# A change to a kernel

A Trainium2 kernel in raw Bass. Each change is traced through the code before it is run; then its result is given, and at the end why.

## The inputs

From the reference program:

~~~python
kernel_name = 'mk_adj_resnorm_d4_adj_256_e5f05c'
~~~

The reference program's inputs, by name, type and shape:

~~~text
x: float32 [128, 64, 256]
adj: float32 [64, 64]
L0_gnn_W1: float32 [256, 128]
L0_gnn_b1: float32 [128]
L0_gnn_W2: float32 [128, 256]
L0_gnn_b2: float32 [256]
L1_gnn_W1: float32 [512, 256]
L1_gnn_b1: float32 [512]
L1_gnn_g1: float32 [512]
L1_gnn_be1: float32 [512]
L1_gnn_W2: float32 [256, 512]
L1_gnn_b2: float32 [256]
L1_gnn_g2: float32 [256]
L1_gnn_be2: float32 [256]
L2_gnn_W_lin: float32 [256, 256]
L2_gnn_W_val: float32 [256, 256]
L2_gnn_a: float32 [4, 64]
L2_gnn_W_out: float32 [256, 256]
L2_gnn_src: int32 [512]
L2_gnn_dst: int32 [512]
L3_gnn_Wg0: float32 [256, 256]
L3_gnn_bg0: float32 [256]
L3_gnn_Wg1: float32 [256, 256]
L3_gnn_bg1: float32 [256]
L3_gnn_Wih: float32 [4, 1024, 256]
L3_gnn_Whh: float32 [4, 1024, 256]
L3_gnn_bih: float32 [4, 1024]
L3_gnn_bhh: float32 [4, 1024]
~~~

## The kernel

This version passes the check below. Parts that the changes do not touch are left out, as marked.

~~~python
from contextlib import ExitStack, contextmanager
import concourse.bass as bass
from concourse import mybir
F32 = mybir.dt.float32
BF16 = mybir.dt.bfloat16
F16 = mybir.dt.float16
I32 = mybir.dt.int32
ALU = mybir.AluOpType
ACT = mybir.ActivationFunctionType
AX = mybir.AxisListType.X
P = 128
N = 64
D = 256
# ... lines 14 to 20 left out
class Chain:
    def __init__(self, eng, sem, entries):
        self.eng, self.sem, self.entries, self.n, self.turns = eng, sem, entries, 0, 0
    def go(self, ins):
        ins.then_inc(self.sem, 1)
        self.n += 1
    def link(self, ins):
        self.go(ins)
        self.eng.wait_ge(self.sem, self.turns + self.n)
    @contextmanager
    def loop(self, count, per_turn, start=0):
        at, outer = self.n, self.turns
        self.eng.sem_inc(self.entries, 1)
        with self.eng.Fori(start, start + count) as i:
            self.turns = outer + (i - start) * per_turn
            yield i
            assert self.n - at == per_turn, (self.n - at, per_turn)
        self.n, self.turns = at + count * per_turn, outer
TABLES = dict(eye=N, not_eye=N, below=N, first=N, from_first=N, tie=N, sub=N, sup=N, same=LEVELS * N,
# ... lines 40 to 46 left out
def constant_tables():
# ... lines 48 to 50 left out
    parts = dict(eye=p == c, not_eye=p != c, below=p > c + 1, first=p == c + 1, from_first=p > c,
# ... lines 52 to 57 left out
class Mem:
    def __init__(self, nc, ctx):
        self.nc, self.ctx = nc, ctx
        self.ps = ctx.enter_context(nc.psum_tensor("ps", [P, 8 * 512], F32))
    def sb(self, name, shape, dt=F32):
        return self.ctx.enter_context(self.nc.sbuf_tensor(name, shape, dt))
    def sem(self, name):
        return self.ctx.enter_context(self.nc.semaphore(name))
def scope(nc, ctx):
    held = []
    def sb(name, shape, dt=F32):
        return ctx.enter_context(nc.sbuf_tensor(name, shape, dt))
    def sem(name):
        held.append(ctx.enter_context(nc.semaphore(name)))
        return held[-1]
# ... lines 73 to 78 left out
    sem.clear = clear
    return sb, sem
def spectral_basis(nc, m, io):
    with ExitStack() as ctx:
        sb, sem = scope(nc, ctx)
        at, width = table_slices()
        tab = sb("tab", [N, width])
        T = {k: tab[:, a:b] for k, (a, b) in at.items()}
        eye = T["eye"]
        adj2 = sb("adj2", [N, 2, N])
        ones = sb("ones", [N, P])
# ... lines 90 to 96 stand in the diff
        heads, rhos, pick = sb("heads", [N, LEVELS]), sb("rhos", [N, LEVELS]), sb("pick", [N, LEVELS, N])
        big = [sb(f"big{i}", [N, N]) for i in range(14)]
        dup = sb("dup", [N, 2 * P])
        ps = m.ps
        tables_in = sem("tables_in")
        adj_in = sem("adj_in")
        bd_zero = sem("bd_zero")
        bd_adj_in = sem("bd_adj_in")
# ... lines 105 to 113 stand in the diff
        reflectors = N - 2
        def c(i, w=1):
            return col[:, i:i + w]
        with nc.Block() as block:
            @block.sync
            def _(sp):
                sp.dma_start(tab[:, :], io["tables"]).then_inc(tables_in, 16)
                sp.dma_start(adj2[:, 0, :], io["adj"]).then_inc(adj_in, 16)
                sp.dma_start(adj2[:, 1, :], io["adj_t"]).then_inc(adj_in, 16)
                sp.wait_ge(tables_in, 16)
                sp.wait_ge(adj_in, 32)
                load_weights(m, io, sp)
                sp.wait_ge(bd_zero, 1)
                for h in range(2):
                    sp.dma_start(m.bd_adj[h * N:(h + 1) * N, h * N:(h + 1) * N], io["adj_t"]).then_inc(bd_adj_in, 16)
                sp.wait_ge(bd_adj_in, 32)
            @block.gpsimd
            def _(pool):
                pool.memset(m.bd_adj[:, :], 0.0).then_inc(bd_zero, 1)
                pool.wait_ge(tables_in, 16)
                pool.wait_ge(adj_in, 32)
                load_rows(m, io, pool)
                pool.memset(m.bd_u[:, :], 0.0).then_inc(bd_zero, 1)
                pool.memset(m.bd_ut[:, :], 0.0).then_inc(bd_zero, 1)
                pool.memset(m.bd_hat[:, :], 0.0).then_inc(bd_zero, 1)
            @block.scalar
# ... lines 140 to 148 stand in the diff
                    act.wait_ge(sq2_in, l * 2 + 2)
                    act.activation(c(59), c(58), ACT.Sqrt).then_inc(sq2_out, 1)
            @block.tensor
            def _(pe):
                pe.wait_ge(tables_in, 16)
# ... lines 154 to 171 stand in the diff
                    mm = pe.matmul(ps[0:N, 512 + l:513 + l], T["same"][:, l * N:(l + 1) * N], heads[:, l:l + 1],
                                   start=True, stop=True)
                mm.then_inc(turn_out, 1)
                with pe.Fori(0, LEVELS) as l:
                    pe.wait_ge(turn_in, l * 4 + 3)
                    pe.matmul(ps[:, 512:512 + 2 * N], ones[:, :], W4[:, 0:2 * N], start=True, stop=True)\
                        .then_inc(turn_out, 1)
                    pe.wait_ge(turn_in, l * 4 + 4)
                    pe.matmul(ps[:, 1024:1024 + 3 * N], ones[:, :], W4[:, N:4 * N], start=True, stop=True)\
                        .then_inc(turn_out, 1)
                    pe.wait_ge(turn_in, l * 4 + 5)
                    pe.sem_inc(pe_turns, 1)
                    pe.matmul(ps[0:N, 0:N], big[8][:, :], eye, start=True, stop=True)
                    pe.matmul(ps[0:N, 512:512 + N], big[9][:, :], eye, start=True, stop=True).then_inc(turn_out, 1)
                    pe.wait_ge(turn_in, l * 4 + 6)
                    pe.sem_inc(pe_turns, 1)
# ... lines 188 to 190 left out
                pe.matmul(ps[0:N, 0:N], vt[:, :], eye, start=True, stop=True).then_inc(turn_out, 1)
                pe.wait_ge(turn_in, 4 * LEVELS + 4)
                pe.matmul(ps[:, 512:512 + N], dup[:, 0:P], big[0][:, :], start=True, stop=True)
                pe.matmul(ps[:, 1024:1024 + N], dup[:, P:2 * P], mat[:, N:2 * N], start=True, stop=True)\
                    .then_inc(turn_out, 1)
            @block.vector
            def _(dve):
                ch = Chain(dve, dve_step, dve_turns)
                link, go = ch.link, ch.go
                tt, ts, stt = dve.tensor_tensor, dve.tensor_scalar, dve.scalar_tensor_tensor
                A = mat[:, 0:N]
                dve.wait_ge(tables_in, 16)
                dve.wait_ge(adj_in, 32)
                link(dve.memset(ones[:, :], 1.0))
                link(dve.memset(col[:, :], 0.0))
                link(dve.tensor_reduce(c(0), adj2[:, :, :], mybir.AxisListType.XY, ALU.add))
                link(tt(big[0][:, :], adj2[:, 0, :], eye, ALU.mult))
                link(dve.tensor_reduce(c(1), big[0][:, :], AX, ALU.add))
                link(tt(c(2), c(0), c(1), ALU.subtract))
                link(ts(c(3), c(2), 1.0, None, ALU.add))
                link(dve.tensor_copy(c(0), c(2)))
                link(ts(c(1), c(2), 0.0, None, ALU.is_gt))
                ts(c(2), c(2), 1e-30, None, ALU.max).then_inc(sqrt_in, 1)
                dve.wait_ge(sqrt_out, 1)
                link(dve.reciprocal(c(4, 2), c(4, 2)))
                link(tt(c(4), c(4), c(1), ALU.mult))
                link(tt(big[1][:, :], adj2[:, 0, :], adj2[:, 1, :], ALU.add))
                link(ts(big[2][:, :], eye, c(0), None, ALU.mult))
                link(stt(big[1][:, :], big[1][:, :], -0.5, big[2][:, :], ALU.mult, ALU.add))
                link(tt(big[3][:, :], adj2[:, 0, :], eye, ALU.add))
                for h in range(2):
                    link(ts(dup[:, h * N:(h + 1) * N], big[1][:, :], c(4), None, ALU.mult))
                link(ts(dup[:, P:P + N], big[3][:, :], c(5), None, ALU.mult))
                dve.tensor_copy(dup[:, P + N:2 * P], dup[:, P:P + N]).then_inc(turn_in, 1)
                dve.wait_ge(turn_out, 1)
                link(ts(A, ps[0:N, 0:N], c(4), None, ALU.mult))
                link(dve.tensor_copy(mat[:, N:2 * N], eye))
                link(dve.tensor_copy(mat[:, 2 * N:3 * N], eye))
                dve.wait_ge(bd_zero, 4)
                link(ts(m.bd_hat[0:N, 0:N], ps[0:N, 512:512 + N], c(5), None, ALU.mult))
# ... lines 231 to 275 stand in the diff
                link(dve.tensor_reduce(c(0), big[0][:, :], AX, ALU.add))
                link(dve.tensor_reduce(c(1), big[1][:, :], AX, ALU.add))
                link(dve.tensor_reduce(c(3), big[2][:, :], AX, ALU.add))
                link(stt(c(2), c(1), -1.0, c(1), ALU.mult, ALU.max))
                link(stt(c(3), c(3), -1.0, c(3), ALU.mult, ALU.max))
                link(tt(c(0), c(0), c(2), ALU.subtract))
                link(tt(c(0), c(0), c(3), ALU.subtract))
                link(ts(c(4), c(1), 0.0, None, ALU.is_ge))
                link(ts(c(4), c(4), 2.0, -1.0, ALU.mult, ALU.add))
                link(tt(heads[:, :], T["headcol"], c(2).broadcast_to([N, LEVELS]), ALU.mult))
                ts(signs[:, :], eye, c(4), None, ALU.mult).then_inc(turn_in, 1)
# ... lines 287 to 289 left out
                link(tt(pick[:, :, :], T["head"].rearrange("p (l n) -> p l n", n=N),
                        sgn_row[:, None, :].broadcast_to([N, LEVELS, N]), ALU.mult))
                link(tt(pick[:, :, :], T["last"].rearrange("p (l n) -> p l n", n=N), pick[:, :, :], ALU.add))
                link(dve.tensor_copy(vt[:, :], eye))
                d, rho, z, abs_z, abs_d, nd, w, zr, mass = (c(i) for i in (0, 8, 28, 29, 30, 31, 32, 33, 34))
                largest, tol, gap, top, ntop, total, hi, half, value = (c(i) for i in range(35, 44))
                neg, right, start, both, shift, mu, own, s0, s1 = (c(i) for i in range(44, 53))
                num, den, z_next, close, keep, square, root, sq2, len2 = (c(i) for i in range(53, 62))
                same, off, part, off1, pad, wts, rest, tmp, fac, inv, new, z_row, origin, tmp2 = (
                    b[:, :] for b in big[0:14])
                with ch.loop(LEVELS, LEVEL_STEPS + 9 * NEWTON) as l:
                    go(tt(W4[:, 0:N], eye, d.broadcast_to([N, N]), ALU.mult))
                    go(stt(abs_d, d, -1.0, d, ALU.mult, ALU.max))
                    go(dve.tensor_copy(rho, rhos[:, bass.ds(l, 1)]))
                    go(dve.tensor_copy(same, T["same"][:, bass.ds(l * N, N)]))
                    link(tt(tmp, pick[:, bass.ds(l, 1), :], vt[:, :], ALU.mult))
                    link(dve.tensor_reduce(z, tmp, AX, ALU.add))
                    link(stt(abs_z, z, -1.0, z, ALU.mult, ALU.max))
                    link(stt(mass, abs_z, 1.0 / ROOT2, abs_d, ALU.mult, ALU.max))
                    ts(W4[:, N:2 * N], eye, mass, None, ALU.mult).then_inc(turn_in, 1)
# ... lines 310 to 313 left out
                    go(ts(off, ps[0:N, 512:512 + N], d, None, ALU.subtract))
                    link(dve.tensor_tensor_reduce(tmp2, ps[0:N, 512 + N:512 + 2 * N], same, 1.0, 0.0,
                                                  ALU.mult, ALU.max, largest))
                    link(ts(nd, zr, ROOT2 * 2.0 ** 21, largest, ALU.mult, ALU.is_gt))
                    go(ts(W4[:, N:2 * N], eye, z, nd, ALU.mult, ALU.mult))
                    go(ts(W4[:, 2 * N:3 * N], eye, nd, None, ALU.mult))
                    link(ts(W4[:, 3 * N:4 * N], eye, w, nd, ALU.mult, ALU.mult))
                    tt(z, z, nd, ALU.mult).then_inc(turn_in, 1)
                    go(stt(tmp, off, -1.0, off, ALU.mult, ALU.max))
                    link(tt(tmp2, T["tie"], off, ALU.subtract))
                    link(stt(tmp, tmp, TIE, tmp2, ALU.is_lt, ALU.mult))
                    link(tt(off, off, tmp, ALU.add))
# ... lines 326 to 333 left out
                    link(ts(tmp, off1, 0.0, BIG, ALU.is_le, ALU.mult))
                    go(ts(tol, largest, 8 * 2.0 ** -24, None, ALU.mult))
                    link(dve.tensor_tensor_reduce(tmp2, off1, tmp, 1.0, BIG, ALU.add, ALU.min, gap))
                    go(ts(ntop, gap, BIG / 2, None, ALU.is_le))
                    link(ts(top, gap, BIG / 2, None, ALU.is_gt))
                    link(tt(total, total, top, ALU.mult))
                    link(stt(hi, gap, ntop, total, ALU.mult, ALU.add))
                    link(ts(half, hi, 0.5, None, ALU.mult))
                    link(ts(tmp, off, half, None, ALU.subtract))
                    link(dve.reciprocal(tmp2, tmp))
                    link(dve.tensor_tensor_reduce(tmp, tmp2, wts, 1.0, 0.0, ALU.mult, ALU.add, value))
# ... lines 345 to 348 left out
                    link(stt(start, right, -2.0, both, ALU.mult, ALU.add))
                    go(stt(mu, start, 1.0, half, ALU.add, ALU.mult))
                    link(ts(origin, off, shift, None, ALU.subtract))
                    link(stt(tmp, origin, 0.0, part, ALU.is_equal, ALU.mult))
                    link(dve.tensor_tensor_reduce(tmp2, wts, tmp, 1.0, 0.0, ALU.mult, ALU.add, own))
                    link(tt(rest, wts, tmp2, ALU.subtract))
                    def newton_step():
                        link(ts(tmp, origin, mu, None, ALU.subtract))
                        link(dve.reciprocal(tmp2, tmp))
                        link(stt(fac, tmp2, 1.0, rest, ALU.mult, ALU.mult, accum_out=s0))
                        link(stt(tmp, fac, 1.0, tmp2, ALU.mult, ALU.mult, accum_out=s1))
                        link(tt(s1, s1, mu, ALU.mult))
                        go(stt(num, s1, mu, own, ALU.mult, ALU.add))
                        link(stt(den, s0, 1.0, s1, ALU.add, ALU.add))
                        link(dve.reciprocal(den, den))
                        link(tt(mu, num, den, ALU.mult))
                    with ch.loop(NEWTON // NEWTON_IN_TURN, 9 * NEWTON_IN_TURN) as _:
# ... lines 366 to 368 left out
                    link(ts(tmp, origin, mu, None, ALU.subtract))
                    go(tt(rest, T["not_eye"], off, ALU.mult))
                    link(ts(tmp2, tmp, 0.0, 1e-20, ALU.is_equal, ALU.mult))
                    go(ts(part, part, nd, None, ALU.mult))
                    link(tt(rest, rest, eye, ALU.subtract))
                    link(tt(tmp, tmp, tmp2, ALU.add))
                    go(dve.reciprocal(inv, tmp))
                    go(ts(tmp2, part, -1.0, 1.0, ALU.mult, ALU.add))
                    link(dve.reciprocal(wts, rest))
                    link(tt(fac, wts, tmp, ALU.mult))
# ... lines 379 to 382 left out
                    go(ts(rest, eye, keep, None, ALU.mult))
# ... lines 384 to 403 left out
                    ts(square, square, 1e-30, None, ALU.max).then_inc(sq2_in, 1)
# ... lines 405 to 407 left out
                    stt(new, tmp, sq2, rest, ALU.mult, ALU.add).then_inc(turn_in, 1)
# ... lines 409 to 415 left out
                dve.tensor_copy(dup[:, 0:N], mat[:, N:2 * N]).then_inc(turn_in, 1)
# ... lines 417 to 430 left out
ROWS = TILES * P
# ... lines 432 to 439 left out
def row_statistics(nc, ch, m, stat, first_tile, tiles):
    ch.eng.sem_inc(ch.entries, 1)
    for t in range(tiles):
        nc.vector.bn_stats(stat[:, t, 0:6], m.X[:, bass.ds(first_tile + t, 1), :]).then_inc(ch.sem, 1)
    ch.n += tiles
    ch.eng.wait_ge(ch.sem, ch.turns + ch.n)
    ch.eng.sem_inc(ch.entries, 1)
# ... lines 447 to 451 left out
def rows_added(nc, m, ch, stat, turned, added, add):
    dve = ch.eng
    def put_together(s):
        dve.wait_ge(ch.sem, ch.turns + ch.n)
        dve.sem_inc(ch.entries, 1)
# ... lines 457 to 461 left out
    def group(g, s, previous):
        dve.wait_ge(turned, g + 1)
        add(m.X[:, bass.ds(g * G, G), :], s).then_inc(added, 1)
# ... lines 465 to 467 left out
        dve.sem_inc(ch.entries, 1)
# ... lines 469 to 472 left out
    dve.sem_inc(added, 2)
# ... lines 474 to 480 left out
def normalise(nc, m, first_tile, tiles):
    for t in range(tiles):
        u = first_tile + t
        x = m.X[:, bass.ds(u, 1), :]
        ins = nc.scalar.activation(x, x, ACT.Identity, bias=m.norm_shift[:, bass.ds(u, 1)],
                                   scale=m.norm_scale[:, bass.ds(u, 1)])
    return ins
def layer_norm(nc, m, tag, out=None):
    with ExitStack() as ctx:
        sb, sem = scope(nc, ctx)
# ... lines 491 to 495 left out
        with nc.Block() as block:
            @block.vector
            def _(dve):
# ... lines 499 to 505 left out
                if out is not None:
                    with dve.Fori(0, TILES // 2) as i:
                        x = m.X[:, bass.ds(i * 2, 1), :]
                        nc.vector.tensor_scalar(x, x, m.mv[:, bass.ds(i * 2, 1), 0], inv[:, bass.ds(i * 2, 1)],
                                                ALU.subtract, ALU.mult).then_inc(even_done, 1)
            @block.scalar
            def _(act):
                act.wait_ge(var_in, 1)
                nc.scalar.activation(root[:, :], var[:, :], ACT.Sqrt).then_inc(root_out, 1)
# ... lines 515 to 518 left out
            if out is not None:
                @block.sync
                def _(sp):
                    view = out.rearrange("(t p) d -> p t d", p=P)
                    with sp.Fori(0, TILES // 8) as i:
                        sp.wait_ge(even_done, i * 4 + 4)
                        sp.wait_ge(odd_done, i * 4 + 4)
                        sp.dma_start(view[:, bass.ds(i * 8, 8), :], m.X[:, bass.ds(i * 8, 8), :]).then_inc(stored, 16)
# ... lines 527 to 537 left out
class WeightSplit:
# ... lines 539 to 573 left out
    def slice_extremes(self, dve, n, s, carrier):
        dve.wait_ge(self.raw_in, (n + 1) * 16)
        dve.sem_inc(carrier, 1)
        dve.tensor_reduce(self.extreme[:, 0, bass.ds(n, 1)], self.slot(s), AX, ALU.max)
        dve.tensor_reduce(self.extreme[:, 1, bass.ds(n, 1)], self.slot(s), AX, ALU.min).then_inc(self.raw_used, 1)
# ... lines 579 to 584 left out
    def find_scale(self, dve, link):
# ... lines 586 to 588 left out
        dve.reciprocal(self.m.split_scale[:, :], self.largest[:, 1:2]).then_inc(self.scale_in, 1)
    def split(self, pool):
        pool.wait_ge(self.scale_in, 1)
        for n in range(SPLITS * 2):
# ... lines 593 to 600 left out
            pool.tensor_tensor(low, raw, high, ALU.subtract).then_inc(self.halves_in, 1)
            pool.wait_ge(self.halves_in, n + 1)
            pool.sem_inc(self.raw_used, 1)
# ... lines 604 to 608 left out
def two_products(nc, m, tag, first):
    ps, w = m.ps, m.weights
# ... lines 611 to 617 left out
    with ExitStack() as ctx:
        sb, sem = scope(nc, ctx)
# ... lines 620 to 626 left out
        ones = sb(f"{tag}_ones", [P, P])
# ... lines 628 to 630 left out
        ones_in, sums_out, sums_in = sem(f"{tag}_ones_in"), sem(f"{tag}_sums_out"), sem(f"{tag}_sums_in")
        step, turns = sem(f"{tag}_step"), sem(f"{tag}_turns")
        with nc.Block() as block:
            @block.gpsimd
            def _(pool):
# ... lines 636 to 639 left out
                with pool.Fori(1, GROUPS) as i:
# ... lines 641 to 643 left out
                    pool.tensor_copy(xs[:, :, :], m.X[:, bass.ds(i * G, G), :]).then_inc(xs_in, 1)
            @block.tensor
            def _(pe):
                pe.wait_ge(m.weights_in, m.weights_total)
                if not first:
                    pe.wait_ge(ones_in, 1)
                    pe.matmul(D_PS[:, 0:P], ones[:, :], m.bd_adj[:, :], start=True, stop=True).then_inc(sums_out, 1)
# ... lines 651 to 695 left out
            def _(act):
                act.wait_ge(m.weights_in, m.weights_total)
                if not first:
                    act.sem_inc(d_used, 1)
# ... lines 700 to 735 left out
            def _(dve):
                ch = Chain(dve, step, turns)
                if first:
                    dve.sem_inc(d_used, 1)
                else:
                    nc.vector.memset(ones[:, :], 1.0).then_inc(ones_in, 1)
                    dve.wait_ge(sums_out, 1)
# ... lines 743 to 753 left out
                def bias_2(i):
                    dve.wait_ge(c_out, i + 1)
                    nc.vector.tensor_tensor(mid[:, :, :], C_PS.rearrange("p (t d) -> p t d", t=G),
                                            b2[:, None, :].broadcast_to([P, G, D]), ALU.add).then_inc(mid_in, 1)
# ... lines 758 to 776 left out
def batch_normed(nc, m, io):
    ps, w, T = m.ps, m.weights, m.T
    HC = 4
# ... lines 780 to 782 left out
    with ExitStack() as ctx:
        sb, sem = scope(nc, ctx)
# ... lines 785 to 791 left out
        var, root, inv, corr, scale, mean, shift = (sb(f"l1_{k}", [P, HC + 2]) for k in
# ... lines 793 to 796 left out
        nrm_in, turned, added = (sem(f"l1_{k}") for k in ("nrm_in", "turned", "added"))
# ... lines 798 to 801 left out
        with nc.Block() as block:
            @block.gpsimd
            def _(pool):
                pool.wait_ge(normed, 1)
                pool.tensor_copy(xs[:, :, :], m.X[:, 0:G, :]).then_inc(xs_in, 1)
                with pool.Fori(1, GROUPS) as i:
                    pool.wait_ge(a_out, i)
                    pool.wait_ge(normed, i + 1)
                    pool.tensor_copy(xs[:, :, :], m.X[:, bass.ds(i * G, G), :]).then_inc(xs_in, 1)
# ... lines 811 to 815 left out
            def _(pe):
# ... lines 817 to 854 left out
                with pe.Fori(0, GROUPS // 2) as i:
                    for s in range(2):
# ... lines 857 to 862 left out
                        mm.then_inc(turned, 1)
            @block.scalar
            def _(act):
# ... lines 866 to 877 left out
                nc.scalar.activation(root[:, 0:HC], var[:, 0:HC], ACT.Sqrt).then_inc(root_out, 1)
                act.wait_ge(scales_in, 1)
                with act.Fori(0, GROUPS) as i:
                    for h in range(HC):
                        act.wait_ge(b2_out, i * HC + h + 1)
                        nc.scalar.activation(hid[:, h, :], B_PS[:, h * GR:(h + 1) * GR], ACT.Relu,
                                             bias=shift[:, h:h + 1], scale=scale[:, h:h + 1]).then_inc(hid_in, 1)
                act.wait_ge(var_in, 2)
                nc.scalar.activation(root[:, HC:], var[:, HC:], ACT.Sqrt).then_inc(root_out, 1)
# ... lines 887 to 894 left out
                with act.Fori(1, GROUPS // 2) as i:
                    for s in range(2):
                        act.wait_ge(turned, i * 2 + s - 1)
                        norm_out(i * 2 + s, s)
            @block.vector
            def _(dve):
# ... lines 901 to 904 left out
                dve.sem_inc(stats_in, HC)
                with dve.Fori(0, GROUPS // 2) as i2:
                    for s in range(2):
                        i = i2 * 2 + s
                        for h in range(HC):
                            dve.wait_ge(b_out, i * HC + h + 1)
                            dve.sem_inc(turns, 1)
# ... lines 912 to 930 left out
                dve.sem_inc(out_in, 1)
                with dve.Fori(0, GROUPS) as i:
                    dve.wait_ge(c_out, i + 1)
                    dve.sem_inc(turns, 1)
# ... lines 935 to 951 left out
def graph_attention(nc, m, io):
    ps, w = m.ps, m.weights
    def bank(k, n=1):
        return ps[:, k * 512:(k + n) * 512]
    with ExitStack() as ctx:
        sb, sem = scope(nc, ctx)
# ... lines 958 to 965 left out
        ones = sb("l2_ones", [P, P], BF16)
# ... lines 967 to 985 left out
        xs_in, turned, xt_in, q_out, v_out, xq_in, v_in, ws_in, gather_out, sum_in, leaky_in, score_out = (
            sem(f"l2_{k}") for k in ("xs_in", "turned", "xt_in", "q_out", "v_out", "xq_in", "v_in", "ws_in",
                                     "gather_out", "sum_in", "leaky_in", "score_out"))
        parts_in, dense_out, dense_in, less_max, exp_in, attn_in, turned2, w_in = (
            sem(f"l2_{k}") for k in ("parts_in", "dense_out", "dense_in", "less_max", "exp_in",
# ... lines 991 to 993 left out
        step, turns, pe_turns, pool_turns, normed = (
            sem(f"l2_{k}") for k in ("step", "turns", "pe_turns", "pool_turns", "normed"))
        nodes_in = sem("l2_nodes_in")
        def pair_edges(eng, e):
            eng.tensor_tensor(pairs[:, e, :].rearrange("p (n m) -> p n m", m=N),
                              at_node[:, 0, e, :, None].broadcast_to([P, N, N]),
                              at_node[:, 1, e, None, :].broadcast_to([P, N, N]), ALU.mult).then_inc(pairs_in, 1)
        with nc.Block() as block:
            @block.sync
            def _(sp):
                sp.dma_start(ends_i[:, :, :], io["edge_ends"]).then_inc(edges_in, 16)
                sp.dma_start(rows_i[:, :, :], io["edge_rows"]).then_inc(edges_in, 16)
                sp.dma_start(log_a[:, :], io["adj_row"].broadcast_to([P, N * N])).then_inc(adj_in, 16)
            @block.gpsimd
            def _(pool):
                pool.wait_ge(nodes_in, 1)
                pair_edges(pool, EC - 1)
                with pool.Fori(0, BLOCKS) as q:
                    with pool.Fori(0, BT) as t:
                        pool.wait_ge(turned, q * BT + t + 1)
                        pool.wait_ge(normed, q * BT + t + 1)
                        pool.tensor_copy(xs[:, :], m.X[:, bass.ds(q * BT + t, 1), :]).then_inc(xs_in, 1)
                    for k in range(CHUNKS):
                        pool.wait_ge(den_in, q * CHUNKS + k + 1)
                        pool.sem_inc(pool_turns, 1)
# ... lines 1019 to 1022 left out
                    pool.sem_inc(pool_turns, 1)
                    with pool.Fori(0, BT // 2) as i:
                        for s in range(2):
                            pool.wait_ge(y_out, q * BT + i * 2 + s + 1)
                            pool.tensor_copy(vs[s], value[:, bass.ds(i * 2 + s, 1), :]).then_inc(staged, 1)
            @block.tensor
            def _(pe):
                pe.sem_inc(turned, 1)
                pe.sem_inc(y_out, 2)
# ... lines 1032 to 1039 left out
                with pe.Fori(0, BLOCKS) as q:
                    def turn(t):
                        u = q * BT + t
                        pe.wait_ge(xs_in, u + 1)
                        pe.wait_ge(v_in, u + 1)
                        for c in range(2):
                            mm = pe.transpose(bank(0)[:, c * P:(c + 1) * P], xs[:, c * P:(c + 1) * P], w["eye"])
                        mm.then_inc(turned, 1)
# ... lines 1048 to 1092 left out
                    def turn_weights(k):
# ... lines 1094 to 1096 left out
                        pe.sem_inc(pe_turns, 1)
# ... lines 1098 to 1101 left out
                    pe.wait_ge(v_in, (q + 1) * BT + 1)
                    pe.wait_ge(parts_in, q + 1)
# ... lines 1104 to 1137 left out
            def _(act):
                act.sem_inc(v_in, 1)
                act.sem_inc(yt_in, 4)
                act.sem_inc(w_kept, 2)
                act.wait_ge(count_in, 1)
                nc.scalar.activation(log_a[:, :], log_a[:, :], ACT.Ln).then_inc(log_in, 1)
                with act.Fori(0, BLOCKS) as q:
                    def keep_turned_x(t):
                        act.wait_ge(turned, q * BT + t + 2)
                        nc.scalar.copy(xt[:, :, :], bank(0)[:, 0:D].rearrange("p (c r) -> p c r", c=2)).then_inc(xt_in, 1)
                    def keep_values(t):
                        act.wait_ge(v_out, q * BT + t + 1)
                        nc.scalar.copy(value[:, bass.ds(t, 1), :], bank(0)[:, None, D:2 * D]).then_inc(v_in, 1)
# ... lines 1151 to 1172 left out
                    def keep(k):
# ... lines 1174 to 1181 left out
                        act.sem_inc(w_kept, 1)
# ... lines 1183 to 1187 left out
                    def stage_weights(t, s):
                        act.wait_ge(y_out, q * BT + t + 1)
                        for b in range(2):
                            nc.scalar.activation(ws[s][:, :, b, :], attn[:, bass.ds(t, 1), :, :], ACT.Copy,
                                                 scale=of_batch[:, b:b + 1]).then_inc(ws_in, 1)
                    def keep_sums_turned(t, s):
                        act.wait_ge(y_out, q * BT + t + 3)
                        for h in range(2):
                            half = slice(h * N, (h + 1) * N)
                            src = bank(2 * s)[half, :].rearrange("p (c h r) -> p c h r", c=2, h=2)
                            nc.scalar.copy(yt[s][half, :, :], src[:, :, h, :]).then_inc(yt_in, 1)
# ... lines 1199 to 1208 left out
            def _(dve):
                ch = Chain(dve, step, turns)
                link = ch.link
                tt, ts, stt = nc.vector.tensor_tensor, nc.vector.tensor_scalar, nc.vector.scalar_tensor_tensor
                dve.sem_inc(dense_in, 2)
                dve.sem_inc(turned2, 2)
                dve.sem_inc(added, 2)
                nc.vector.memset(ones[:, :], 1.0).then_inc(ones_in, 1)
# ... lines 1217 to 1222 left out
                dve.sem_inc(nodes_in, 1)
# ... lines 1224 to 1239 left out
                stt(log_a[:, :], ps[:, :], 1.0, log_a[:, :], ALU.max, ALU.mult).then_inc(count_in, 1)
# ... lines 1241 to 1246 left out
                with ch.loop(BLOCKS, EC + 4 + CHUNKS * (soften + finish) + BT * (tile_steps + query_steps)) as q:
# ... lines 1248 to 1259 left out
                    dve.sem_inc(turns, 1)
# ... lines 1261 to 1269 left out
                    nc.vector.tensor_copy(part[2][:, :, :], score[:, :, :]).then_inc(parts_in, 1)
                    def less_maximum(k):
# ... lines 1272 to 1282 left out
                        tt(x, x, top[:, :, None].broadcast_to([P, NODES, N]), ALU.subtract).then_inc(less_max, 1)
                        dve.wait_ge(less_max, v + 1)
                    def normalise(k):
# ... lines 1286 to 1292 left out
                        nc.vector.reciprocal(den, den).then_inc(den_in, 1)
# ... lines 1294 to 1314 left out
def skip_lstms(nc, m, io):
    ps, T = m.ps, m.T
    with ExitStack() as ctx:
        sb, sem = scope(nc, ctx)
        wx = [sb(f"wx{s}", [P, 8 * D]) for s in range(2)]
        wh = sb("wh", [P, 8 * D])
        scale = sb("lstm_scale", [P, 2])
# ... lines 1322 to 1358 left out
        with nc.Block() as block:
# ... lines 1360 to 1377 left out
            def _(pe):
                for p in range(1, SKIPS + 1):
# ... lines 1380 to 1388 left out
                    def from_rows(i, t, c, order):
                        nodes = slice(t, t + (nw - 1) * p + 1, p)
                        for q in order:
                            bank, col = gate_bank(c, q), q * D + c * P
# ... lines 1393 to 1402 left out
                    def from_state(t, c, order, last):
                        for q in order:
                            col = q * D + c * P
# ... lines 1406 to 1425 left out
            def _(act):
                act.sem_inc(gates_free, 2)
                act.wait_ge(bias_sum, 1)
                for p in range(1, SKIPS + 1):
                    nb, nw, C, n = shape(p)
                    with act.Fori(0, n) as i:
                        for t, c, order, u, g in each_unit(p):
                            unit = units[p - 1] + i * (2 * p) + u
                            act.wait_ge(state_in_primed, unit + 1)
                            for j, q in enumerate(order):
                                act.wait_ge(gates_out, gates[p - 1] + i * (8 * p - 2) + g + j + 1)
                                ins = nc.scalar.activation(
# ... lines 1438 to 1440 left out
                                    scale=scale[:, min(p, 2) - 1:min(p, 2)])
                                ins.then_inc(gates_in, 1)
                            act.wait_ge(gates_in, gates[p - 1] + i * (8 * p - 2) + g + len(order))
                            act.sem_inc(gates_free, 1)
# ... lines 1445 to 1447 left out
            def _(dve):
                tt = nc.vector.tensor_tensor
                dve.wait_ge(bias_in, 32)
                dve.sem_inc(state_in_primed, 2)
# ... lines 1452 to 1456 left out
                for p in range(1, SKIPS + 1):
                    nb, nw, C, n = shape(p)
                    with ch.loop(n // alternate(p), (4 * (p - 1) + 4 * p) * alternate(p)) as turn:
                        for s, (t, c, order, u, g) in [(s, x) for s in range(alternate(p)) for x in each_unit(p)]:
# ... lines 1461 to 1479 left out
                            tt(low, h, high, ALU.subtract).then_inc(state_in, 1)
                            dve.wait_ge(state_in, unit + 1)
                            dve.sem_inc(state_in_primed, 1)
            @block.gpsimd
            def _(pool):
                pool.sem_inc(kept, 2)
                for p in range(1, SKIPS + 1):
                    nb, nw, C, n = shape(p)
                    def keep(i, slot):
                        pool.wait_ge(state_in, units[p - 1] + (i + 1) * (2 * p))
                        pool.sem_inc(pool_turns, 1)
# ... lines 1491 to 1503 left out
def turn_and_add(nc, m):
    ps, T = m.ps, m.T
    O_PS = [ps[:, 0:1024], ps[:, 1024:2048]]
    with ExitStack() as ctx:
        sb, sem = scope(nc, ctx)
        fixed = [sb(f"turn_fixed{s}", [P, 2, GR]) for s in range(2)]
        stat = sb("turn_stat", [P, 2, G, 8])
        fixed_in, turned, added, step, turns, pool_turns = (
            sem(f"turn_{k}") for k in ("fixed_in", "turned", "added", "step", "turns", "pool_turns"))
        with nc.Block() as block:
            @block.gpsimd
            def _(pool):
# ... lines 1516 to 1524 left out
                with pool.Fori(1, GROUPS // 2) as i:
                    for s in range(2):
                        pool.wait_ge(turned, i * 2 + s - 1)
                        pool.sem_inc(pool_turns, 1)
                        join(i * 2 + s, s)
            @block.tensor
            def _(pe):
                with pe.Fori(0, GROUPS // 2) as i:
                    for s in range(2):
# ... lines 1534 to 1539 left out
                        mm.then_inc(turned, 1)
# ... lines 1541 to 1547 left out
def program(nc, io, out):
    with ExitStack() as ctx:
# ... lines 1550 to 1564 left out
        with ExitStack() as inner:
            m.T = inner.enter_context(nc.sbuf_tensor("T1", [P, 2, ROWS], F32))
# ... lines 1567 to 1570 left out
        with ExitStack() as inner:
            m.T = inner.enter_context(nc.sbuf_tensor("T3", [P, 2, ROWS], F32))
# ... lines 1573 to 1580 left out
def kernel(**inputs):
# ... lines 1582 to 1623 left out
    io["largest"] = nc.dram_tensor("largest", (P, 1), F32, kind="Internal").ap()
# ... lines 1625 to 1627 left out
~~~

## The check

Each version is built for the chip and then run in the instruction-level simulator with its race detector on. The run must end, and the outputs must be finite and agree with the reference within bounds. A version can fail by a data race, a semaphore race, a deadlock, NaN or inf, wrong values, a read of memory that it has not written, or a refusal by the build. The simulator fills memory that was never written with NaN and refuses most reads of bytes that still belong to an earlier tile.

## Change 1, to the kernel above

~~~diff
--- before.py
+++ after.py
@@ -90,7 +90,11 @@
         mat = sb("mat", [N, 3 * N])
         signs = sb("signs", [N, N])
         col = sb("col", [N, 64])
-        row = sb("row", [1, 6 * N])
+        row_half, row_u, row_q, row_tmp = (sb(f"row_{k}", [1, N]) for k in ("half", "u", "q", "tmp"))
+        row_scaled = [sb(f"row_scaled{s}", [1, N]) for s in range(2)]
+        row_dot = sb("row_dot", [1, 1])
+        vecs = sb("vecs", [N, N - 2])
+        tails = sb("tails", [N, N - 2, 2])
         vt = sb("vt", [N, N])
         sgn_row = sb("sgn_row", [N, N])
         W4 = sb("W4", [N, 4 * N])
@@ -105,9 +109,10 @@
         dve_step = sem("eig_dve_step")
         sqrt_in, sqrt_out = sem("sqrt_in"), sem("sqrt_out")
         turn_in, turn_out = sem("turn_in"), sem("turn_out")
-        parts_in, square_out, sums_out = sem("parts_in"), sem("square_out"), sem("sums_out")
-        v_in, prods_out = sem("v_in"), sem("prods_out")
-        rows_in, update_out = sem("rows_in"), sem("update_out")
+        tail_in, pair_out, x_row_out, half_in = sem("tail_in"), sem("pair_out"), sem("x_row_out"), sem("half_in")
+        v_in, a_in, a_v_out, minus_in = sem("v_in"), sem("a_in"), sem("a_v_out"), sem("minus_in")
+        scaled_in, rows_in, update_out = sem("scaled_in"), sem("rows_in"), sem("update_out")
+        q_v_out, q_row_in, q_update_out, q_in = (sem(k) for k in ("q_v_out", "q_row_in", "q_update_out", "q_in"))
         sq2_in, sq2_out = sem("sq2_in"), sem("sq2_out")
         pe_turns = sem("pe_turns")
         dve_turns = sem("dve_turns")
@@ -140,9 +145,16 @@
             def _(act):
                 act.wait_ge(sqrt_in, 1)
                 act.activation(c(4, 2), c(2, 2), ACT.Sqrt).then_inc(sqrt_out, 1)
-                with act.Fori(0, reflectors) as k:
-                    act.wait_ge(square_out, k + 1)
-                    act.activation(c(7), ps[0:N, 1536:1537], ACT.Sqrt).then_inc(sqrt_out, 1)
+                for k in range(reflectors):
+                    act.wait_ge(pair_out, k + 1)
+                    act.activation(c(7), ps[0:N, 0:1], ACT.Sqrt).then_inc(sqrt_out, 1)
+                    act.wait_ge(x_row_out, k + 1)
+                    act.activation(row_half[:, :], ps[0:1, 512:512 + N], ACT.Copy, scale=0.5).then_inc(half_in, 1)
+                    act.wait_ge(minus_in, k + 1)
+                    act.activation(row_scaled[k % 2][:, :], row_half[:, :], ACT.Copy, scale=col[0:1, 24:25])\
+                        .then_inc(scaled_in, 1)
+                    act.wait_ge(q_v_out, k + 1)
+                    act.activation(row_q[:, :], ps[0:1, 1536:1536 + N], ACT.Copy).then_inc(q_row_in, 1)
                 with act.Fori(0, LEVELS) as l:
                     act.wait_ge(sq2_in, l * 2 + 1)
                     act.activation(c(59), c(58), ACT.Sqrt).then_inc(sq2_out, 1)
@@ -154,18 +166,30 @@
                 pe.wait_ge(turn_in, 1)
                 pe.matmul(ps[:, 0:N], dup[:, 0:P], eye, start=True, stop=True)
                 pe.matmul(ps[:, 512:512 + N], dup[:, P:2 * P], eye, start=True, stop=True).then_inc(turn_out, 1)
-                with pe.Fori(0, reflectors) as k:
-                    pe.wait_ge(parts_in, k + 1)
-                    pe.matmul(ps[:, 1536:1537], ones[:, :], c(10), start=True, stop=True).then_inc(square_out, 1)
-                    pe.matmul(ps[:, 0:2], ones[:, :], c(11, 2), start=True, stop=True).then_inc(sums_out, 1)
+                def q_update(k):
+                    pe.wait_ge(q_row_in, k + 1)
+                    pe.matmul(ps[0:N, 2560:2560 + N], row_scaled[k % 2][:, :], row_q[:, :], start=True, stop=True)\
+                        .then_inc(q_update_out, 1)
+                for k in range(reflectors):
+                    pe.wait_ge(tail_in, k + 1)
+                    pe.matmul(ps[0:N, 0:2], tails[:, k, 0:1].broadcast_to([N, N]), tails[:, k, :], start=True, stop=True)\
+                        .then_inc(pair_out, 1)
+                    pe.matmul(ps[0:1, 512:512 + N], tails[:, k, 0:1], eye, start=True, stop=True).then_inc(x_row_out, 1)
+                    if k:
+                        q_update(k - 1)
+                    pe.wait_ge(a_in, k + 1)
                     pe.wait_ge(v_in, k + 1)
-                    pe.sem_inc(pe_turns, 1)
-                    pe.matmul(ps[0:1, 512:512 + 3 * N], c(13), mat[:, :], start=True, stop=True).then_inc(prods_out, 1)
+                    pe.matmul(ps[0:1, 1024:1024 + N], vecs[:, k:k + 1], mat[:, 0:N], start=True, stop=True)\
+                        .then_inc(a_v_out, 1)
+                    pe.wait_ge(scaled_in, k + 1)
                     pe.wait_ge(rows_in, k + 1)
-                    pe.sem_inc(pe_turns, 1)
-                    pe.matmul(ps[0:N, 1024:1024 + 2 * N], row[:, 0:N], row[:, N:3 * N], start=True, stop=False)
-                    pe.matmul(ps[0:N, 1024:1024 + N], row[:, N:2 * N], row[:, 0:N], start=False, stop=True)\
+                    pe.matmul(ps[0:N, 2048:2048 + N], row_scaled[k % 2][:, :], row_u[:, :], start=True, stop=False)
+                    pe.matmul(ps[0:N, 2048:2048 + N], row_u[:, :], row_scaled[k % 2][:, :], start=False, stop=True)\
                         .then_inc(update_out, 1)
+                    pe.wait_ge(q_in, k + 1)
+                    pe.matmul(ps[0:1, 1536:1536 + N], vecs[:, k:k + 1], mat[:, N:2 * N], start=True, stop=True)\
+                        .then_inc(q_v_out, 1)
+                q_update(reflectors - 1)
                 pe.wait_ge(turn_in, 2)
                 pe.matmul(ps[0:N, 0:N], ones[:, 0:N], signs[:, :], start=True, stop=True)
                 for l in range(LEVELS):
@@ -231,45 +255,52 @@
                 link(dve.tensor_copy(m.root_deg2[0:N, :], c(5)))
                 link(dve.tensor_copy(m.root_deg2[N:P, :], c(5)))
                 link(ts(m.bd_hat[N:P, N:P], ps[N:P, 512:512 + N], m.root_deg2[N:P, :], None, ALU.mult))
-                alpha, below_sq = ps[0:N, 0:1], ps[0:N, 1:2]
-                x, v, tau, some, none, sign = c(9), c(13), c(14), c(16), c(17), c(18)
-                size, length, diff, inv_beta, inv_diff, factor = c(19), c(20), c(21), c(22), c(23), c(24)
-                row_v, row_w, row_q, row_p = (row[:, i * N:(i + 1) * N] for i in range(4))
+                square, alpha = ps[0:N, 0:1], ps[0:N, 1:2]
+                half_sign, some, least, signed, size, gamma, inverse, minus = (c(i) for i in range(17, 25))
+                link(dve.tensor_copy(tails[:, :, 1], T["first"][:, 0:reflectors]))
                 def reflect(k):
-                    below, first = T["below"][:, bass.ds(k, 1)], T["first"][:, bass.ds(k, 1)]
-                    from_first = T["from_first"][:, bass.ds(k, 1)]
-                    a_k = A[:, bass.ds(k, 1)]
-                    stt(c(10), a_k, from_first, a_k, ALU.mult, ALU.mult)
-                    tt(c(11), a_k, first, ALU.mult)
-                    stt(c(12), a_k, below, a_k, ALU.mult, ALU.mult).then_inc(parts_in, 1)
-                    go(tt(x, a_k, below, ALU.mult))
-                    dve.wait_ge(sums_out, k + 1)
-                    go(ts(some, below_sq, 0.0, None, ALU.is_gt))
-                    go(ts(none, below_sq, 0.0, None, ALU.is_le))
-                    go(ts(sign, alpha, 0.0, 2.0, ALU.is_ge, ALU.mult))
-                    link(ts(size, alpha, -1.0, None, ALU.mult))
-                    go(ts(sign, sign, -1.0, None, ALU.add))
-                    go(tt(size, size, alpha, ALU.max))
+                    e_k, mask = T["first"][:, k:k + 1], T["from_first"][:, k:k + 1]
+                    update = ps[0:N, 2048:2048 + N]
+                    if k == 0:
+                        tt(tails[:, k, 0:1], A[:, k:k + 1], mask, ALU.mult).then_inc(tail_in, 1)
+                        dve.sem_inc(a_in, 1)
+                    else:
+                        dve.wait_ge(update_out, k)
+                        stt(tails[:, k, 0:1], update[:, k:k + 1], A[:, k:k + 1], mask, ALU.add, ALU.mult).then_inc(tail_in, 1)
+                        tt(A, A, update, ALU.add).then_inc(a_in, 1)
+                    dve.wait_ge(pair_out, k + 1)
+                    link(ts(half_sign, alpha, 0.0, -0.5, ALU.is_ge, ALU.add))
+                    go(ts(signed, e_k, half_sign, 2.0, ALU.mult, ALU.mult))
+                    go(ts(size, alpha, half_sign, 2.0, ALU.mult, ALU.mult))
+                    go(ts(least, square, 1e-30, None, ALU.max))
+                    link(ts(some, square, 1e-28, None, ALU.is_gt))
                     dve.wait_ge(sqrt_out, k + 2)
-                    link(tt(length, c(7), none, ALU.add))
-                    link(stt(diff, length, size, sign, ALU.add, ALU.mult))
-                    link(nc.vector.reciprocal(c(22, 2), c(20, 2)))
-                    stt(v, x, inv_diff, first, ALU.mult, ALU.add).then_inc(v_in, 1)
-                    link(stt(tau, inv_beta, sign, diff, ALU.mult, ALU.mult))
-                    link(tt(tau, tau, some, ALU.mult))
-                    link(ts(factor, tau, tau, -0.5, ALU.mult, ALU.mult))
-                    dve.wait_ge(prods_out, k + 1)
-                    link(dve.tensor_copy(row_v, ps[0:1, 512 + 2 * N:512 + 3 * N]))
-                    go(ts(row_p, ps[0:1, 512:512 + N], tau[0:1, :], None, ALU.mult))
-                    go(ts(row_q, ps[0:1, 512 + N:512 + 2 * N], tau[0:1, :], None, ALU.mult))
-                    link(dve.tensor_tensor_reduce(row[:, 4 * N:5 * N], ps[0:1, 512:512 + N], row_v, factor[0:1, :],
-                                                  0.0, ALU.mult, ALU.add, row[:, 5 * N:5 * N + 1]))
-                    stt(row_w, row_v, row[:, 5 * N:5 * N + 1], row_p, ALU.mult, ALU.add).then_inc(rows_in, 1)
-                    dve.wait_ge(update_out, k + 1)
-                    link(tt(mat[:, 0:2 * N], mat[:, 0:2 * N], ps[0:N, 1024:1024 + 2 * N], ALU.subtract))
-                with ch.loop(reflectors // 2, 2 * 18) as i:
-                    reflect(i * 2)
-                    reflect(i * 2 + 1)
+                    stt(vecs[:, k:k + 1], signed, c(7), tails[:, k, 0:1], ALU.mult, ALU.add).then_inc(v_in, 1)
+                    link(stt(gamma, size, c(7), least, ALU.mult, ALU.add))
+                    link(dve.reciprocal(inverse, gamma))
+                    dve.wait_ge(half_in, k + 1)
+                    link(stt(row_half[:, k + 1:k + 2], half_sign[0:1, :], col[0:1, 7:8], row_half[:, k + 1:k + 2],
+                             ALU.mult, ALU.add))
+                    ts(minus, inverse, some, -2.0, ALU.mult, ALU.mult).then_inc(minus_in, 1)
+                    dve.wait_ge(minus_in, k + 1)
+                    dve.wait_ge(a_v_out, k + 1)
+                    link(dve.tensor_tensor_reduce(row_tmp[:, :], ps[0:1, 1024:1024 + N], row_half[:, :], minus[0:1, :],
+                                                  0.0, ALU.mult, ALU.add, row_dot[:, :]))
+                    stt(row_u[:, :], row_half[:, :], row_dot[:, :], ps[0:1, 1024:1024 + N], ALU.mult, ALU.add)\
+                        .then_inc(rows_in, 1)
+                    q_done(k - 1)
+                def q_done(k):
+                    if k < 0:
+                        dve.sem_inc(q_in, 1)
+                        return
+                    dve.wait_ge(q_update_out, k + 1)
+                    tt(mat[:, N:2 * N], mat[:, N:2 * N], ps[0:N, 2560:2560 + N], ALU.add).then_inc(q_in, 1)
+                for k in range(reflectors):
+                    reflect(k)
+                dve.wait_ge(update_out, reflectors)
+                link(tt(A, A, ps[0:N, 2048:2048 + N], ALU.add))
+                q_done(reflectors - 1)
+                dve.wait_ge(q_in, reflectors + 1)
                 link(tt(big[0][:, :], A, eye, ALU.mult))
                 link(tt(big[1][:, :], A, T["sub"], ALU.mult))
                 link(tt(big[2][:, :], A, T["sup"], ALU.mult))
~~~

### Trace

1. The diff, hunk by hunk.
 - Buffers: `row` [1, 6N] goes. `row_half`, `row_u`, `row_q`, `row_tmp`, `row_scaled[0..1]`, `row_dot`, `vecs` [64, 62] and `tails` [64, 62, 2] come.
 - Semaphores: seven go (`parts_in`, `square_out`, `sums_out`, `v_in`, `prods_out`, `rows_in`, `update_out`) and fifteen come, three of them under kept names.
 - ScalarE: 62 unrolled turns, reading banks 0, 1 and 3.
 - TensorE: writes pair to bank 0, x row to 1, A·v to 2, Q·v to 3, update to 4, Q update to 5.
 - VectorE: `reflect(k)` and `q_done(k)` unrolled; the `ch.loop` over reflectors goes.

2. Space. `vecs` is 248 bytes and `tails` 496 bytes per partition. Seven rows of 256 bytes and one scalar come; 1536 bytes of `row` go. Growth is about 1 KiB, so no sum is needed.

3. Algebra. `first` is p == c+1, so the pair matmul gives square = |x|² and alpha = x[k+1]. `half_sign` is ±0.5, and `signed` is ±e_k, so v = x ± |x|e. `size` is |alpha|, so gamma = |x|² + |alpha||x| and tau = 1/gamma. `minus` is -2·tau·some, and `row_half` becomes v/2 after column k+1 is patched, so `row_scaled` = -tau·v. `row_dot` = (v·Av/2)(-2·tau) = -tau·vAv. `row_u` = Av + dot·v/2. The two products give -tau(v(Av)ᵀ + (Av)vᵀ) + tau²(vAv)vvᵀ, which is the two-sided reflection. Q gains -tau·v(vᵀQ), as the old code subtracted. For square = 0, gamma is at least 1e-30, its reciprocal 1e30 is finite, and `some` = 0 makes the update zero. Values hold.

4. Column indices. `range(17, 25)` puts `minus` at c(24). ScalarE reads `scale=col[0:1, 24:25]` and VectorE reads `col[0:1, 7:8]` for the root, which `activation(c(7), ...)` writes. These agree. The name `square` is later rebound to a column, but only after all `reflect` calls; nothing breaks.

5. First trip, k = 0. `tt(tails[:, 0, 0:1], ...)` raises `tail_in` to 1, and `sem_inc(a_in, 1)` gives 1. A was written through `link`, so it has landed before that increment. TensorE writes bank 0 and bank 1. `sqrt_out` was 1 from the degree root, so `wait_ge(sqrt_out, k + 2)` needs 2, which turn 0 gives. `v_in` = 1 releases A·v; `minus_in` = 1 releases `row_scaled[0]`; `rows_in` and `scaled_in` release the update. `q_done(-1)` adds 1 to `q_in`, and Q·v follows with `q_v_out` = 1.

6. Trip k = 1. VectorE waits `update_out` 1, then writes `tails[:, 1, 0:1]` and A. TensorE writes banks 0 and 1, then `q_update(0)` waits `q_row_in` 1, which ScalarE raises at the end of its turn 0. VectorE's `q_done(0)` waits `q_update_out` 1 and gives `q_in` = 2; TensorE needs 2 for Q·v of turn 1. Is there a cycle? `q_update(0)` comes before A·v(1) on TensorE and depends only on turn 0, so no.

7. Last trip. After k = 61 `q_update(61)` waits `q_row_in` 62. VectorE waits `update_out` 62, adds to A, runs `q_done(61)` with `q_update_out` 62, then waits `q_in` 63 = 1 + 62. `turn_in` then reaches 2. No wait is short. `sqrt_out` ends at 63 and is awaited at 63. The removed loop carried 36 links per turn; its assertion goes with it, and the LEVELS loop measures from its own `at`.

8. Does a buffer get overwritten too early?
 - `row_scaled[k % 2]` is rewritten at k+2 after `minus_in` k+3, which VectorE raises after `q_done(k)` waited on `q_update_out` k+1. Closed.
 - `row_q` is rewritten after `q_v_out` k+2, for which TensorE waited on `q_in` k+2, after `q_update(k)` completed. Closed.
 - `row_half` is rewritten after `x_row_out` k+2, which follows `tail_in`, `update_out` k+1 and `rows_in` k+1. Closed.
 - `row_u` is rewritten after `update_out` k+1. `c(7)` is rewritten after the next pair, while its last readers finished before `a_v_out` and `minus_in`. Closed.

9. Same-engine reads on VectorE: `tails[:, k, 0:1]` is read back after `wait_ge(pair_out, k + 1)`, which needs `tail_in`. A's write under `a_in` is read next after `update_out`, which needed `a_in`. `signed`, `size` and `least` are `go`, but the `link` on `some` waits for the full count. `minus` has its own wait. Q's add is followed by a wait on `q_update_out` that needs `q_in`. All ordered.

10. PSUM write against read. Bank 1 is rewritten after `half_in` was awaited; bank 2 after `rows_in`; bank 3 after `q_row_in`; bank 4 after `a_in`, with the tail read covered by `tail_in`; bank 5 after `q_in`. Bank 0's VectorE reads end at the `some` link, and its ScalarE read is covered by `sqrt_out`. No write meets a reader.

11. Read against read: both ScalarE's `activation(c(7), ps[0:N, 0:1], ACT.Sqrt)` and VectorE's `ts(half_sign, alpha, ...)` start from `pair_out` k+1, in bank 0, quadrants 0 and 1, with nothing between them. The old code put the square in bank 3 and the sums in bank 0. The Trainium skill's PSUM page states that two engines reading one bank and quadrant at once collide on the chip. No byte is written by either, so the values are unaffected in a byte-level race model. Whether the simulator's detector counts two reads as a bank conflict is not shown by any line; this suspicion stays open.

12. Legality. The stationary `broadcast_to([N, N])` has step 0 along the free dimension, with partitions from dim 0. K = 1 products with one-partition operands occur in the old code too, with shapes that fit one bank. `row_u`'s `stt` has one PSUM input, and so does the tail `stt`. All SBUF inputs start in quadrant 0. `ACT.Copy` with a pointer scale is a plain affine. The accumulating pair in bank 4 uses `start=True` then `start=False` on one region. Nothing is refused by a stated rule.

13. Unwritten reads: `tails[:, :, 1]` is filled by a linked copy, column 0 by turn k before use, `row_half` in full by the Copy, and `vecs` per column. Nothing is read before it is written.

14. Weighing. Counts, values and write orders close. The riskiest new access is the shared bank 0 read of step 11. No write is in it: the next write of bank 0 waits on `tail_in`, behind both readers. The forecast is a pass, with a bank conflict as the main alternative.

Verdict before the run: it passes the check (chance of passing: 63 in 100).

### Result

The version failed with a data race.

~~~text
PsumBankConflict: PSUM bank conflict (core 0): Activation READ(ps) and the earlier DVE READ(ps) both use PSUM bank 0, partitions 0-31, and nothing orders them: the earlier instruction is DVE instruction #30 and engine Activation is only synchronized with DVE instructions through #29.
Prior Instruction I-1588 : DVE TensorScalarPtr wait:S[pair_out]>=1 out=[dt.float32@col_set+17:[[64, 64], [1, 1]]] in=[dt.float32@ps_set+1:[[4096, 64], [1, 1]], 0, -0.5] op0=AluOpType.is_ge reverse0=False op1=AluOpType.add reverse1=False apply_transpose=False is_tensor_scalar_addr=False is_scalar_tensor_tensor=False is_tensor_tensor_scan=False negate_second_output=False  update:S[eig_dve_step]++1
Current Instruction I-97 : ACT Activation wait:S[pair_out]>=1 out=[dt.float32@col_set+7:[[64, 64], [1, 1]]] in=[dt.float32@ps_set:[[4096, 64], [1, 1]], 0, 1, 0] func=ActivationFunctionType.Sqrt  update:S[sqrt_out]++1
~~~

## Trying a fix

Step 11 found this fault and left it open. Activation I-97 (`Sqrt`) and DVE I-1588 (`half_sign`, DVE instruction #30) both wait only for `pair_out` >= 1, then read bank 0, partitions 0-31. Placing VectorE's existing `sqrt_out` wait before its first bank read orders them, also for `size`, `least` and `some`.

~~~diff
--- before.py
+++ after.py
@@ -270,4 +270,5 @@
                         tt(A, A, update, ALU.add).then_inc(a_in, 1)
                     dve.wait_ge(pair_out, k + 1)
+                    dve.wait_ge(sqrt_out, k + 2)
                     link(ts(half_sign, alpha, 0.0, -0.5, ALU.is_ge, ALU.add))
                     go(ts(signed, e_k, half_sign, 2.0, ALU.mult, ALU.mult))
@@ -275,5 +276,4 @@
                     go(ts(least, square, 1e-30, None, ALU.max))
                     link(ts(some, square, 1e-28, None, ALU.is_gt))
-                    dve.wait_ge(sqrt_out, k + 2)
                     stt(vecs[:, k:k + 1], signed, c(7), tails[:, k, 0:1], ALU.mult, ALU.add).then_inc(v_in, 1)
                     link(stt(gamma, size, c(7), least, ALU.mult, ALU.add))
~~~

All four VectorE reads of bank 0 now follow the completed ScalarE read, and the next ScalarE read follows `tail_in`, hence the `some` link. The counts are unchanged and `Sqrt` needs nothing from the moved span, so no deadlock comes in. The other banks have one reading engine within the reflections. A remaining risk is turn 1, never reached before: A is read for the tail and then overwritten without a wait between. In-order execution on VectorE should cover that. Chance of passing: 80 in 100.

The patched version failed with a data race.

~~~text
RaceCondition: Single-core race (core 0)
WRITE(mat) without proper synchronization with prior op READ(mat) which is DVE instruction #43, but this WRITE is only synchronized with DVE instructions through #42.
Prior Instruction I-1612 : DVE TensorScalarPtr wait:S[update_out]>=1 out=[dt.float32@tails_set+2:[[124, 64], [1, 1]]] in=[dt.float32@ps_set+2049:[[4096, 64], [1, 1]], dt.float32@mat_set+1:[[192, 64], [1, 1]], dt.float32@tab_set+257:[[1670, 64], [1, 1]]] op0=AluOpType.add reverse0=False op1=AluOpType.mult reverse1=False apply_transpose=False is_tensor_scalar_addr=False is_scalar_tensor_tensor=True is_tensor_tensor_scan=False negate_second_output=False  update:S[tail_in]++1
Current Instruction I-1613 : DVE TensorTensor out=[dt.float32@mat_set:[[192, 64], [1, 64]]] in=[dt.float32@mat_set:[[192, 64], [1, 64]], dt.float32@ps_set+2048:[[4096, 64], [1, 64]]] op=AluOpType.add  update:S[a_in]++1
~~~

### A second try, on top of the first

The run shows that the bank 0 conflict is gone; the first repair held, and a fault that it hid now shows. In turn 1 DVE instruction #43 (I-1612) computes the tail: it reads column 1 of `mat` and raises `tail_in`. The next instruction, I-1613, is `tt(A, A, update, ALU.add)`, which writes columns 0 to 63 of `mat`. Its last wait is I-1612's own `update_out` >= 1, so it is synchronized only through #42. Turn 0 lacks this pair, as it has no `tt` on A. A repair has to let the tail read finish before A is overwritten. The tail already raises `tail_in` to k + 1, so a VectorE wait for that count suffices and leaves TensorE free to start the pair product. A `link` would need another increment on the tail.

~~~diff
--- before.py
+++ after.py
@@ -268,4 +268,5 @@
                         dve.wait_ge(update_out, k)
                         stt(tails[:, k, 0:1], update[:, k:k + 1], A[:, k:k + 1], mask, ALU.add, ALU.mult).then_inc(tail_in, 1)
+                        dve.wait_ge(tail_in, k + 1)
                         tt(A, A, update, ALU.add).then_inc(a_in, 1)
                     dve.wait_ge(pair_out, k + 1)
~~~

The wait covers the tail in every turn from k = 1, and only that preceding instruction raises the count, so it cannot deadlock. The next `tail_in` increment follows it in program order. Of the other VectorE rewrites without a link, `signed` is ordered through other engines by `v_in` and `a_v_out`, `row_dot` by `rows_in` and `update_out`, Q by `q_in` and `q_update_out`. The risk left is a later turn or the values, neither reached so far. Chance of passing: 83 in 100.

The patched version passed the check.

The run confirms both orders together: ScalarE's bank 0 read before VectorE's, and the tail read before A's overwrite. It cures both faults; the patched version was not run on a chip. VectorE's four reads of bank 0 now wait for the `Sqrt`, and A's add waits for the tail. The first try's "In-order execution on VectorE should cover that" is false: the second run refused exactly that.

## Why change 1 failed

The deciding rule, which step 11 took from the Trainium skill's PSUM page, counts reads against reads. Before the change the square stood in bank 3 for ScalarE and the sums in bank 0 for VectorE.

The second rule comes from the second run: in the check, queue order on VectorE alone does not order a write after an earlier read of the same bytes. Before, A's subtraction came after waits on `sums_out` and `update_out`.

A chip is exposed to the bank conflict too. The page measured ScalarE-read with VectorE-read as `PSUM_COLLISION`, mostly with wrong data for colliding reads. That used streams of accesses; whether these one-column reads would meet in a given run was not tested. Of the second fault only the check's refusal is shown.

The trace in hindsight. Step 11 found the exact pair and the rule, then left it open: "Whether the simulator's detector counts two reads as a bank conflict is not shown by any line". Step 14 kept it only as the main alternative and forecast a pass, with "No write is in it". Its "Counts, values and write orders close" is false as well: the overwrite of A, described below, was not ordered. The old code also pointed there, with its separate banks and separate semaphores `square_out` and `sums_out`.

Step 10 is true as far as it goes, but "No write meets a reader" does not cover two readers.

Step 9 ends with "All ordered", but it follows only values that are read back. It leaves out the write after a read on one engine: from k = 1 the tail reads a column of A, and the next instruction overwrites A. Step 8 does not list A either, so the trace named no second fault.

Step 2 miscounts: the new rows are six, not seven. They replace the 1536 bytes of `row`, so growth is 248 + 496 + 4 = 748 bytes, not about 1 KiB. Its conclusion stands.

Step 7 speaks of 36 links per turn. The 36 counts `go` and `link` increments of two reflections, 20 of them by `link`; what it says of the assertion stands.

To carry over. When a change brings accesses together in one PSUM bank, list every engine that reads or writes that bank and quadrant. Accesses by two different engines there, with nothing ordering them, conflict, even two reads of different columns. Then check each VectorE write for an earlier VectorE read of the same bytes: a wait that VectorE has passed or an explicit drain should cover that read, directly or through another engine.
